# A change to a kernel

A Trainium2 kernel in raw Bass. Each change is traced through the code before it is run; then its result is given, and at the end why.

## The inputs

From the reference program:

~~~python
kernel_name = 'mk_macaron_d1_jaxref_r4_2db4b9'
_drawn_inputs = setup_inputs
def setup_inputs(seed: int=0):
    np.random.seed(seed)
    _w = jnp.asarray
    def _L0_attn_setup():
        import jax, jax.numpy as jnp
        import numpy as np
        import math
        DIM = 256
        ATTN_DIM = 256
        B, S = (2, 1024)
        key = jax.random.key(seed)
        k1, k2, k3 = jax.random.split(key, 3)
        x = jax.random.normal(k1, (B, S, DIM), dtype=jnp.float32)
        W_qkv = jax.random.normal(k2, (3 * ATTN_DIM, DIM), dtype=jnp.float32) * (1.0 / math.sqrt(DIM))
        b_qkv = jax.random.normal(k3, (3 * ATTN_DIM,), dtype=jnp.float32) * 0.01
        return {'x': x, 'W_qkv': W_qkv, 'b_qkv': b_qkv}
    _L0_attn_in = _L0_attn_setup()
    def _L0_ffn_setup():
        import jax, jax.numpy as jnp
        import numpy as np
        D_MODEL = 256
        D_FF = 512
        NUM_EXPERTS = 16
        TOP_K = 2
        CAPACITY_FACTOR = 1.25
        BATCH, SEQ = (4, 512)
        key = jax.random.key(seed)
        k0, k1, k2, k3 = jax.random.split(key, 4)
        x = jax.random.normal(k0, (BATCH, SEQ, D_MODEL), jnp.float32)
        gate_w = jax.random.normal(k1, (NUM_EXPERTS, D_MODEL), jnp.float32) / np.float32(np.sqrt(D_MODEL))
        w1 = jax.random.normal(k2, (NUM_EXPERTS, D_MODEL, D_FF), jnp.float32) / np.float32(np.sqrt(D_MODEL))
        w2 = jax.random.normal(k3, (NUM_EXPERTS, D_FF, D_MODEL), jnp.float32) / np.float32(np.sqrt(D_FF))
        return {'x': x, 'gate_w': gate_w, 'w1': w1, 'w2': w2}
    _L0_ffn_in = _L0_ffn_setup()
    _d = {'L0_attn_x': _L0_attn_in['x'], 'L0_attn_W_qkv': _L0_attn_in['W_qkv'], 'L0_attn_b_qkv': _L0_attn_in['b_qkv'], 'L0_ffn_gate_w': _L0_ffn_in['gate_w'], 'L0_ffn_w1': _L0_ffn_in['w1'], 'L0_ffn_w2': _L0_ffn_in['w2']}
    _x0 = _d['L0_attn_x']
    _d['L0_attn_x'] = jax.random.normal(jax.random.fold_in(jax.random.key(seed), 1), (8, 1024, 256), dtype=_x0.dtype)
    del _x0
    return _d
def setup_inputs(seed=0):
    import zlib
    import numpy as np
    out = dict(_drawn_inputs(seed))
    spreads = {}
    factors = {}
    for name, (base, spread) in spreads.items():
        noise = np.random.default_rng([zlib.crc32(name.encode()), seed]).standard_normal(out[name].shape)
        drawn = base * np.exp(spread * noise) if base else spread * noise
        out[name] = jnp.asarray(drawn.astype(out[name].dtype))
    for name, factor in factors.items():
        out[name] = (out[name] * factor).astype(out[name].dtype)
    return out
~~~

## The kernel

This version passes the check below. Parts that the changes do not touch are left out, as marked.

~~~python
from contextlib import ExitStack
import numpy as np
import concourse.bass as bass
from concourse import mybir
F32 = mybir.dt.float32
F32R = mybir.dt.float32r
BF16 = mybir.dt.bfloat16
F16 = mybir.dt.float16
I32 = mybir.dt.int32
U32 = mybir.dt.uint32
ALU = mybir.AluOpType
ACT = mybir.ActivationFunctionType
AX = mybir.AxisListType
P = 128
BATCH, SEQ, D = 8, 1024, 256
T = BATCH * SEQ
E, FF, TOPK = 16, 512, 2
CAP = int(1.25 * T * TOPK / E)
DC = D // P
FC = FF // P
TPC = SEQ // P
HALF = TPC // 2
CHUNKS = T // SEQ
TPE = CAP // P
NST = E * TPE
GRP = 2
GPE = TPE // GRP
# ... lines 28 to 34 stand in the diff
BANK = 512
NSLOT = E * CAP
PICKS = TOPK * TPC
NXG = 10
WIDE = 4
NYO = 5
AHEAD = 7
NYB = 8
assert CAP % P == 0 and TPE % GRP == 0 and PAIR % NXG == 0 and PAIR % NYO == 0
def after(eng, sem, n):
    if not (isinstance(n, int) and n <= 0):
        eng.wait_ge(sem, n)
def stand_alone(eng, s):
    eng.sem_inc(s.stood_alone, 1)
def in_turn(eng, first, last, body):
    body(first)
    with eng.Fori(first + 1, last) as i:
        body(i)
    body(last)
# ... lines 54 to 57 left out
def setup_constants(nc, ctx, s, gate_wT):
    def sb(name, shape, dt):
        return ctx.enter_context(nc.sbuf_tensor(name, shape, dt))
    s.ident = sb("ident", [P, P], F32)
# ... lines 62 to 65 left out
    s.iota_tile = sb("iota_tile", [P, NST], F16)
# ... lines 67 to 72 stand in the diff
    s.minus_half = sb("minus_half", [P, TPC], F32)
# ... lines 74 to 76 left out
    s.chosen_by = sb("chosen_by", [P, E], I32)
    s.gather_idx = sb("gather_idx", [P, NST], U32)
    s.scatter_idx = sb("scatter_idx", [P, NST], U32)
    s.pick_slot = sb("pick_slot", [P, CHUNKS * PICKS], U32)
# ... lines 81 to 83 left out
    s.preloaded = ctx.enter_context(nc.semaphore("preloaded"))
    s.psum = ctx.enter_context(nc.psum_tensor("psum", [P, 8 * BANK], F32))
    tmp = ExitStack()
# ... lines 87 to 92 stand in the diff
    s.constants_ok = ctx.enter_context(nc.semaphore("constants_ok"))
    with nc.Block() as block:
# ... lines 95 to 98 left out
        def _(pool):
# ... lines 100 to 105 stand in the diff
                (s.ident_bf, 1.0, ALU.not_equal, -1, 1),
# ... lines 107 to 112 left out
        def _(dve):
            dve.memset(s.ident[:], 0.0).then_inc(filled, 1)
# ... lines 115 to 118 left out
            dve.memset(s.minus_half[:], -0.5)
# ... lines 120 to 126 stand in the diff
            dve.memset(s.chunk_at[:], 0.0)
            dve.tensor_copy(s.spare[:], spare_i[:]).then_inc(s.constants_ok, 1)
# ... lines 129 to 131 left out
def norm_factors(pool, s, mv, vareps, rstd, shift, sem, c):
# ... lines 133 to 142 left out
class Router:
    CHOSEN = 7
    def __init__(self, nc, ctx, s, name, source, rows, banks, last_banks=None, picks=False):
        def sb(n, shape, dt):
            return ctx.enter_context(nc.sbuf_tensor(f"{name}_{n}", shape, dt))
        def sem(n):
            return s.sems.enter_context(nc.semaphore(f"{name}_{n}"))
        self.nc, self.s, self.source, self.banks, self.last_banks = nc, s, source, banks, last_banks
# ... lines 151 to 157 stand in the diff
        self.vareps = sb("vareps", [P, TPC], F32)
        self.rstd = sb("rstd", [P, TPC], F32)
        self.shift = sb("shift", [P, TPC], F32)
# ... lines 161 to 165 left out
        self.idf = sb("idf", [P, TOPK, TPC], F32)
# ... lines 167 to 169 left out
        self.wt = sb("wt", [P, TOPK, TPC], F32)
# ... lines 171 to 177 stand in the diff
        self.rank_i = sb("rank_i", [P, TOPK, TPC], I32)
        self.high = sb("high", [P, TOPK, TPC], I32)
        self.low = sb("low", [P, TOPK, TPC], I32)
        self.lowf = sb("lowf", [P, TOPK, TPC], F32)
        self.over = sb("over", [P, TOPK, TPC], F32)
# ... lines 183 to 197 stand in the diff
        self.chosen_ok = sem("chosen_ok")
# ... lines 199 to 213 stand in the diff
        banks = self.banks_of(c)
        b = banks[u % len(banks)]
        return self.s.psum[:, b * BANK:(b + 1) * BANK]
    def wait_bank(self, pe, u, c):
        banks = self.banks_of(c)
        if banks is self.last_banks:
            return
# ... lines 221 to 227 stand in the diff
        after(sp, self.normed, (c - 1) * TPC + (h + 1) * HALF)
        sp.dma_start(self.xc[:, h * HALF:(h + 1) * HALF, :], self.half(self.source, c, h)).then_inc(self.x_in[h], 16)
# ... lines 230 to 240 stand in the diff
                dve.wait_ge(self.x_in[j // HALF], c * 16 + 16)
            last = dve.bn_stats(self.stats[:, j, :], self.xc[:, j, :])
# ... lines 243 to 252 left out
    def pool_scale(self, pool, c):
        pool.wait_ge(self.meanvar, c + 1)
        norm_factors(pool, self.s, self.mv, self.vareps, self.rstd, self.shift, self.scaled, c)
    def act_norm(self, act, c, tiles=range(TPC)):
# ... lines 257 to 265 stand in the diff
            pe.wait_ge(self.normed, c * TPC + 2 * u + 2)
            self.wait_bank(pe, u, c)
# ... lines 268 to 274 stand in the diff
            after(act, self.logits, c)
        for u in units:
            act.wait_ge(self.turned, c * 4 + u + 1)
            act.activation(self.xnT[:, :, 2 * u * P:(2 * u + 2) * P],
                           self.bank(u, c).rearrange("p (d t) -> p d t", d=DC), ACT.Copy).then_inc(self.read[u], 1)
# ... lines 280 to 314 left out
        def link(ins):
            self.links += 1
            ins.then_inc(self.chain, 1)
            dve.wait_ge(self.chain, c * self.CHAIN + self.links)
        return link
    def dve_largest(self, dve, c):
        self.links = 0
        link = self.dve_link(dve, c)
# ... lines 323 to 330 left out
    def dve_choose(self, dve, c):
        link = self.dve_link(dve, c)
# ... lines 333 to 339 left out
        link(dve.reciprocal(self.rsum[:], self.sum2[:]))
        if self.picks:
# ... lines 342 to 348 stand in the diff
            self.oh[:].rearrange("p k j e -> p (k j) e"),
            s.iota_e[:].unsqueeze(1).to_broadcast([P, TOPK * TPC, E]),
            self.idf[:].rearrange("p k j -> p (k j)").unsqueeze(2).to_broadcast([P, TOPK * TPC, E]), ALU.is_equal))
        dve.tensor_tensor(self.chosen[:], self.oh[:, 0], self.oh[:, 1], ALU.add).then_inc(self.chosen_ok, 1)
        assert self.links == self.CHOSEN
    def pool_gates(self, pool, c):
        pool.wait_ge(self.chain, c * self.CHAIN + self.CHOSEN)
        pool.tensor_tensor(
            self.gt[:].rearrange("p k j e -> p (k j) e"), self.oh[:].rearrange("p k j e -> p (k j) e"),
# ... lines 358 to 366 stand in the diff
        after(pe, self.carried, c)
        self.wait_bank(pe, 5, c)
        n = TPC * E
        bank = self.bank(5, c)
# ... lines 371 to 377 left out
    def dve_place(self, dve, c):
        link = self.dve_link(dve, c)
# ... lines 380 to 382 left out
        for k in range(TOPK):
            last = dve.tensor_tensor(self.rk[:, k], self.oh[:, k], counts, ALU.mult)
        last.then_inc(self.read[5], 1)
        dve.wait_ge(self.read[5], c + 1)
        with self.nc.allow_low_precision("counts up to TPC per partition, exact in bfloat16"):
            dve.tensor_reduce(self.taken[:], self.chosen[:].rearrange("p j e -> p e j"), AX.X, ALU.add)
        link(dve.tensor_reduce(self.rank[:].rearrange("p k j -> p (k j)"),
# ... lines 390 to 406 stand in the diff
        if 0 in tiles:
            after(dve, self.listed, c)
        for j in tiles:
            dve.tensor_scalar(self.onehot_row[:, j, 0, :], s.iota_tile[:, 0:P], self.lowf[:, 0, j:j + 1],
                              None, ALU.is_equal)
            for k in range(TOPK):
                dve.tensor_scalar(self.onehot_tile[:, j, k, :], s.iota_tile[:], self.tilef[:, k, j:j + 1],
                                  s.token[:, j:j + 1], ALU.is_equal, ALU.mult).then_inc(self.onehots, 1)
    def pool_onehots(self, pool, c):
        pool.wait_ge(self.chain, c * self.CHAIN + self.CHAIN)
        after(pool, self.listed, c)
        stand_alone(pool, self.s)
        for j in range(TPC):
            pool.tensor_scalar(self.onehot_row[:, j, 1, :], self.s.iota_tile[:, 0:P],
                               self.lowf[:, 1, j:j + 1], None, ALU.is_equal).then_inc(self.row_onehots, 1)
    def pe_list(self, pe, c):
        self.wait_bank(pe, 6, c)
        n = TPC * TOPK
        for i in range(n):
            j, k = i // TOPK, i % TOPK
            pe.wait_ge(self.onehots, c * n + i + 1)
            if k == 1:
                pe.wait_ge(self.row_onehots, c * TPC + j + 1)
            last = pe.matmul(self.bank(6, c)[:, 0:NST], self.onehot_row[:, j, k, :], self.onehot_tile[:, j, k, :],
                             start=(i == 0), stop=(i == n - 1))
        last.then_inc(self.listed, 1)
# ... lines 433 to 436 left out
    def dve_list(self, dve, c):
        s = self.s
        dve.wait_ge(self.listed, c + 1)
        found = self.bank(6, c)[:, 0:NST]
        dve.tensor_scalar(self.taken_slot[:], found, 1.0, s.chunk_at[:, 0:1], ALU.min, ALU.mult)
        dve.tensor_tensor(s.slots[:], found, s.slots[:], ALU.add).then_inc(self.read[6], 1)
        dve.wait_ge(self.read[6], c + 1)
# ... lines 444 to 449 stand in the diff
        base = CHUNKS * self.CHAIN
        n = 0
        def link(ins):
            nonlocal n
# ... lines 454 to 461 stand in the diff
        link(dve.scalar_tensor_tensor(tok[:], s.slots[:], -1.0, emp[:], ALU.add, ALU.add))
        dve.tensor_copy(s.scatter_idx[:], tok[:])
        dve.memset(s.carry[:], 0.0)
        dve.memset(s.chunk_at[:], 0.0)
        link(dve.memset(s.slots[:], 0.0))
def route_phase(nc, s, name, source):
    with ExitStack() as ctx:
        r = Router(nc, ctx, s, name, source, s.rows1, banks=list(range(7)), picks=True)
        scratch = [ctx.enter_context(nc.sbuf_tensor(f"{name}_fin{i}", [P, NST], F32)) for i in range(3)]
        spare_zeroed = ctx.enter_context(nc.semaphore(f"{name}_spare_zeroed"))
        end = CHUNKS - 1
# ... lines 473 to 483 left out
                def step(c):
                    if there(c, 2):
                        r.load(sp, c + 2, 0)
                        r.load(sp, c + 2, 1)
                    if there(c, 1):
                        r.store_rows(sp, c + 1)
# ... lines 490 to 508 left out
                def step(c):
                    if there(c, 2):
                        r.pool_scale(pool, c + 2)
                    r.pool_onehots(pool, c)
# ... lines 513 to 517 left out
                def step(c):
                    if there(c, 1):
                        r.act_turn(act, c + 1)
                        r.act_exp(act, c + 1)
                    if there(c, 2):
                        r.act_norm(act, c + 2)
# ... lines 524 to 529 left out
                def step(c):
                    r.dve_largest(dve, c)
                    if not (isinstance(c, int) and c == 0):
                        r.dve_list(dve, c - 1)
                    r.dve_choose(dve, c)
                    if there(c, 2):
                        r.dve_stats(dve, c + 2)
                    r.dve_place(dve, c)
                    r.dve_onehots(dve, c)
# ... lines 539 to 545 left out
                def step(c):
                    if there(c, 1):
                        r.pe_gate_start(pe, c + 1)
                    r.pe_rank(pe, c)
                    if there(c, 1):
                        r.pe_gate_end(pe, c + 1)
                    else:
                        r.pe_count(pe)
                    r.pe_list(pe, c)
# ... lines 555 to 558 left out
def expert_phase(nc, s, name, rows, stream=None):
    with ExitStack() as ctx:
        def sb(n, shape, dt):
            return ctx.enter_context(nc.sbuf_tensor(f"{name}_{n}", shape, dt))
        def sem(n):
            return s.sems.enter_context(nc.semaphore(f"{name}_{n}"))
# ... lines 565 to 571 left out
        xg = [sb(f"xg{i}", [P, GRP, width], F32) for i in range(NXG)]
# ... lines 573 to 575 left out
        hh = [sb(f"hh{i}", [P, FC, GT], F32R) for i in range(2)]
# ... lines 577 to 589 stand in the diff
# ... lines 590 to 595 left out
        scattered = [sem(f"scattered{i}") for i in range(NYO)]
# ... lines 597 to 600 left out
        end = NPAIR - 1
        def ahead(i, j, n, part):
            if j + n < PAIR:
                part(i, j + n)
            elif i is not end:
                part(i + 1, j + n - PAIR)
        with nc.Block() as block:
            @block.sync
            def _(sp):
                def load(e, p):
                    after(sp, w_split, e * 4 - 4)
                    w1 = s.w1[bass.ds(e * D, D), :].rearrange("(c p) f -> p c f", p=P)
# ... lines 613 to 641 stand in the diff
                    b = j % NXG
                    after(pool, weighted, (i * PAIR + j + 1 - NXG) * GRP)
                    stand_alone(pool, s)
                    for t in range(GRP):
                        k = (j % GPE) * GRP + t
                        pool.indirect_dma_start(
                            xg[b][:, t, :], None, rows[:, :],
                            bass.IndirectOffsetOnAxis(gidx[j // GPE][:, k:k + 1], axis=0),
                        ).then_inc(gathered[b], 16)
                def scatter(i, j):
                    b = j % NYO
# ... lines 653 to 662 stand in the diff
                    for q in gathered[w * GPE:(w + 1) * GPE]:
# ... lines 664 to 692 stand in the diff
            def _(pe):
# ... lines 694 to 704 left out
                def small(bank, sem):
                    pe.matmul(bank[:, 0:E], s.ones_bf[:], s.ident_bf[:, 0:E], start=True, stop=True).then_inc(sem, 1)
# ... lines 707 to 713 stand in the diff
                                k = d * GRP + t
                                last = pe.transpose(px[j % 2][:, k * P:(k + 1) * P],
# ... lines 716 to 722 stand in the diff
                def mm_up(i, j):
                    def some(tiles):
                        p, w, n_rows = j % 2, j // GPE, tiles * P
                        pe.wait_ge(x_lo, i * PAIR + j + 1)
# ... lines 727 to 775 left out
                chosen_by = [None, None]
# ... lines 777 to 781 left out
            def _(act):
# ... lines 783 to 787 left out
                def gelu(i, j):
                    p = j % 2
                    for q in range(2):
                        act.wait_ge(up, (i * PAIR + j) * 2 + q + 1)
# ... lines 792 to 795 left out
# ... lines 796 to 802 stand in the diff
                        return
                    after(act, scattered[y], (i * 2 + j // NYO) * 16 * GRP)
                    for t in range(GRP):
                        act.activation(yo[y][:, t, :], po[j % 2][:, t * D:(t + 1) * D], ACT.Copy,
                                       scale=xg[b][:, t, bass.ds(i * 2 + D + w, 1)]).then_inc(weighted, 1)
                def body(i):
# ... lines 809 to 859 left out
def attention_phase(nc, s, name):
    with ExitStack() as ctx:
        def sb(n, shape, dt):
            return ctx.enter_context(nc.sbuf_tensor(f"{name}_{n}", shape, dt))
        def sem(n):
            return s.sems.enter_context(nc.semaphore(f"{name}_{n}"))
# ... lines 866 to 873 left out
        shift = sb("shift", [P, TPC], F32)
# ... lines 875 to 890 left out
# ... lines 891 to 897 stand in the diff
# ... lines 898 to 904 left out
        normed = sem("normed")
# ... lines 906 to 924 left out
        bank = [psum[:, i * BANK:(i + 1) * BANK] for i in range(8)]
# ... lines 926 to 929 left out
        end = BATCH - 1
# ... lines 931 to 944 left out
        def bodies(eng, body):
            for b in range(BATCH):
# ... lines 947 to 954 stand in the diff
                def load_xa(b):
                    after(sp, normed, b * TPC)
                    for h in range(2):
                        after(sp, x1_out[h], b * 16)
                        sp.dma_start(xa[:, h * HALF:(h + 1) * HALF, :], r.half(s.x, b, h)).then_inc(xa_in[h], 16)
# ... lines 960 to 962 left out
                def load_xr(b, h):
                    after(sp, summed, (b - 1) * TPC + (h + 1) * HALF)
                    sp.wait_ge(x1_out[h], b * 16 + 16)
                    sp.dma_start(xr[:, h * HALF:(h + 1) * HALF, :], r.half(s.x1, b, h)).then_inc(xr_in[h], 16)
                def store_x2(b, h):
                    sp.wait_ge(summed, b * TPC + (h + 1) * HALF)
                    sp.dma_start(r.half(s.out, b, h), x2[:, h * HALF:(h + 1) * HALF, :]).then_inc(x2_out[h], 16)
                def body(b):
                    load_xr(b, 1)
# ... lines 972 to 986 stand in the diff
                with nc.allow_non_contiguous_dma("a bias per partition, once"):
# ... lines 988 to 995 left out
                for b in range(1, BATCH):
                    body(b)
# ... lines 998 to 1007 stand in the diff
                    pool.wait_ge(meanvar, b + 1)
                    norm_factors(pool, s, mv, vareps, rstd, shift, scaled, b)
                def bias(b, h):
                    pool.wait_ge(xr_in[h], b * 16 + 16)
                    rows = slice(h * HALF, (h + 1) * HALF)
# ... lines 1013 to 1024 left out
                def body(b):
# ... lines 1026 to 1033 left out
                    else:
# ... lines 1035 to 1052 stand in the diff
                    for u in units:
                        pe.wait_ge(normed, b * TPC + 2 * u + 2)
# ... lines 1055 to 1124 left out
                def body(b):
# ... lines 1126 to 1129 left out
                    for i in range(TPC):
                        turn_p(b, i)
                        if routed(b) and i == 5:
# ... lines 1133 to 1140 stand in the diff
                            r.pe_turn(pe, b - 1, [i - 1])
# ... lines 1142 to 1152 left out
                pe.wait_ge(w_ok, 3)
# ... lines 1154 to 1164 stand in the diff
                    if 0 in tiles:
                        act.wait_ge(scaled, b * NORM_STEPS + NORM_STEPS)
                        after(act, x_turned, b * XT)
                    for j in tiles:
                        act.activation(xan[:, j, :], xa[:, j, :], ACT.Identity, bias=shift[:, j:j + 1],
                                       scale=rstd[:, j:j + 1]).then_inc(normed, 1)
# ... lines 1171 to 1240 left out
            def _(dve):
                def combine(b, u):
                    pair = (2 * u, 2 * u + 1)
                    dve.wait_ge(xa_in[u * 2 // HALF], b * 16 + 16)
                    for k in range(TOPK):
                        first = b * PICKS + 4 * u + 2 * k
                        dve.wait_ge(y_in[first % NYB // 2], (first // NYB + 1) * 32)
                        for j in pair:
                            g, at = first + j % 2, b * PICKS + k * TPC + j
                            last = dve.scalar_tensor_tensor(xa[:, j, :], yb[g % NYB][:], s.pick_wt[:, at:at + 1],
# ... lines 1251 to 1319 left out
                def body(b):
                    for u in range(PROJ_V):
                        low_v(b, [u])
# ... lines 1323 to 1338 stand in the diff
                            norm_stats(b + 1, range((i - 3) * HALF, (i - 2) * HALF))
# ... lines 1340 to 1349 left out
                    if b is not end:
                        low_qk(b + 1, range(0, 4))
# ... lines 1352 to 1366 stand in the diff
                norm_mean_var(0)
                dve.wait_ge(w_in, 16 * 3)
                dve.tensor_scalar(bqk[:, 0:DC], bqk[:, 0:DC], SCALE, None, ALU.mult)
                dve.tensor_scalar(raw_w[:, :, 0:D], raw_w[:, :, 0:D], SCALE, None, ALU.mult).then_inc(w_ok, 1)
# ... lines 1371 to 1373 left out
                dve.tensor_tensor(wl[:], raw_w[:], wh[:].bitcast(F32), ALU.subtract).then_inc(w_ok, 1)
# ... lines 1375 to 1387 stand in the diff
    s.rows1, s.y1 = rows1, y1
# ... lines 1389 to 1395 left out
def kernel(L0_attn_x, L0_attn_W_qkv, L0_attn_b_qkv, L0_ffn_gate_w, L0_ffn_w1, L0_ffn_w2):
# ... lines 1397 to 1404 left out
        "w2": np.ascontiguousarray(L0_ffn_w2).reshape(E * FF, D),
# ... lines 1406 to 1412 stand in the diff
    out = nc.dram_tensor("out", (T + CAP, D), F32, kind="ExternalOutput").ap()
# ... lines 1414 to 1416 left out
~~~

## The check

Each version is built for the chip and then run in the instruction-level simulator with its race detector on. The run must end, and the outputs must be finite and agree with the reference within bounds. A version can fail by a data race, a semaphore race, a deadlock, NaN or inf, wrong values, a read of memory that it has not written, or a refusal by the build. The simulator fills memory that was never written with NaN and refuses most reads of bytes that still belong to an earlier tile.

## Change 1, to the kernel above

~~~diff
--- before.py
+++ after.py
@@ -28,7 +28,8 @@
 GT = GRP * P
 PAIR = 2 * GPE
 NPAIR = E // 2
-ROW = D + E
+ROW = 288
+TOKEN = D + E
 EPS = 1e-5
 SCALE = 1.0 / 16.0
 MASKED = -1e30
@@ -67,6 +68,7 @@
     s.gw_in = ctx.enter_context(nc.semaphore("const_gw_in"))
     s.iota_e = sb("iota_e", [P, E], F32)
     s.token = sb("token", [P, TPC], F32)
+    s.lost = sb("lost", [P, PICKS], F32)
     s.spare = sb("spare", [P, NST], F32)
     s.gw = sb("gw", [P, DC, E], F32)
     s.zeros = sb("zeros", [P, D], F32)
@@ -87,6 +89,7 @@
     iota_i = tmp.enter_context(nc.sbuf_tensor("iota_i", [P, NST], I32))
     spare_i = tmp.enter_context(nc.sbuf_tensor("spare_i", [P, NST], I32))
     token_i = tmp.enter_context(nc.sbuf_tensor("token_i", [P, TPC], I32))
+    lost_i = tmp.enter_context(nc.sbuf_tensor("lost_i", [P, PICKS], I32))
     filled = ctx.enter_context(nc.semaphore("const_filled"))
     iotas = ctx.enter_context(nc.semaphore("const_iotas"))
     s.stood_alone = ctx.enter_context(nc.semaphore("stood_alone"))
@@ -100,6 +103,7 @@
             pool.iota(iota_i[:], [[1, NST]], base=0, channel_multiplier=0).then_inc(iotas, 1)
             pool.iota(spare_i[:], [[0, E], [P, TPE]], base=T + 1, channel_multiplier=1).then_inc(iotas, 1)
             pool.iota(token_i[:], [[P, TPC]], base=1, channel_multiplier=1).then_inc(iotas, 1)
+            pool.iota(lost_i[:], [[P, PICKS]], base=NSLOT, channel_multiplier=1).then_inc(iotas, 1)
             pool.wait_ge(filled, 5)
             for m, fill, op, step, mult in (
                 (s.ident, 1.0, ALU.not_equal, -1, 1),
@@ -120,7 +124,8 @@
             dve.memset(s.zeros[:], 0.0)
             dve.memset(s.carry[:], 0.0)
             dve.memset(s.slots[:], 0.0)
-            dve.wait_ge(iotas, 3)
+            dve.wait_ge(iotas, 4)
+            dve.tensor_copy(s.lost[:], lost_i[:])
             dve.tensor_copy(s.iota_tile[:], iota_i[:])
             dve.tensor_copy(s.iota_e[:], iota_i[:, 0:E])
             dve.tensor_copy(s.token[:], token_i[:])
@@ -151,7 +156,10 @@
         self.rows, self.picks = rows, picks
         self.CHAIN = 13 if picks else 11
         self.xc = sb("xc", [P, TPC, D], F32)
-        self.xn = sb("xn", [P, TPC, D], F32)
+        if picks:
+            self.xn = [sb("xn", [P, TPC, D], F32)] * 2
+        else:
+            self.xn = [sb(f"xn{q}", [P, TPC, ROW], F32) for q in range(2)]
         self.xnT = sb("xnT", [P, DC, SEQ], F32)
         self.stats = sb("stats", [P, TPC, 6], F32)
         self.mv = sb("mv", [P, TPC, 2], F32)
@@ -171,7 +179,6 @@
         self.oh = sb("oh", [P, TOPK, TPC, E], F32)
         self.chosen = sb("chosen", [P, TPC, E], BF16)
         self.gt = sb("gt", [P, TOPK, TPC, E], F32)
-        self.gate = sb("gate", [P, TPC, E], F32)
         self.taken = sb("taken", [P, E], BF16)
         self.rk = sb("rk", [P, TOPK, TPC, E], F32)
         self.rank = sb("rank", [P, TOPK, TPC], F32)
@@ -183,15 +190,19 @@
         self.tile1 = sb("tile1", [P, TOPK, TPC], F32)
         self.tilef = sb("tilef", [P, TOPK, TPC], F32)
         self.at_slot = sb("at_slot", [P, TOPK, TPC], F32)
-        self.onehot_row = sb("onehot_row", [P, TPC, TOPK, P], F16)
-        self.onehot_tile = sb("onehot_tile", [P, TPC, TOPK, NST], F16)
-        self.taken_slot = sb("taken_slot", [P, NST], F32)
+        if picks:
+            self.onehot_row = sb("onehot_row", [P, TPC, TOPK, P], F16)
+            self.onehot_tile = sb("onehot_tile", [P, TPC, TOPK, NST], F16)
+            self.taken_slot = sb("taken_slot", [P, NST], F32)
+        else:
+            self.to_slot = sb("to_slot", [P, PICKS], U32)
         self.x_in = [sem(f"x_in{h}") for h in range(2)]
         self.stat = sem("stat")
         self.meanvar = sem("meanvar")
         self.scaled = sem("scaled")
         self.normed = sem("normed")
-        self.xn_out = sem("xn_out")
+        if picks:
+            self.xn_out = sem("xn_out")
         self.turned = sem("turned")
         self.logits = sem("logits")
         self.chain = sem("chain")
@@ -199,15 +210,19 @@
         if not picks:
             self.gate_parts = sem("gate_parts")
             self.gate_ok = sem("gate_ok")
-            self.gate_out = sem("gate_out")
+            self.padded = sem("padded")
+            self.sent = [sem(f"sent{q}") for q in range(2)]
         self.ranked = sem("ranked")
-        self.onehots = sem("onehots")
-        self.row_onehots = sem("row_onehots")
-        self.listed = sem("listed")
-        self.added = sem("added")
+        if picks:
+            self.onehots = sem("onehots")
+            self.row_onehots = sem("row_onehots")
+            self.listed = sem("listed")
+            self.added = sem("added")
         self.carried = sem("carried")
         self.counted = sem("counted")
         self.read = [sem(f"read{u}") for u in range(7)]
+    def xn_of(self, c):
+        return self.xn[0 if self.picks else c % 2]
     def banks_of(self, c):
         return self.last_banks if self.last_banks and isinstance(c, int) and c == CHUNKS - 1 else self.banks
     def bank(self, u, c):
@@ -221,7 +236,7 @@
         if len(banks) == 1 and u > 0:
             after(pe, self.read[u - 1], c + 1)
         else:
-            after(pe, self.read[u if len(banks) > 1 else 6], c)
+            after(pe, self.read[u if len(banks) > 1 else 5], c)
     def half(self, dram, c, h):
         return dram[bass.ds(c * SEQ + h * HALF * P, HALF * P), :].rearrange("(j p) d -> p j d", p=P)
     def load(self, sp, c, h):
@@ -230,11 +245,7 @@
     def store_rows(self, sp, c):
         sp.wait_ge(self.normed, c * TPC + TPC)
         dst = self.rows[bass.ds(c * SEQ, SEQ), 0:D]
-        sp.dma_start(dst.rearrange("(j p) d -> p j d", p=P), self.xn[:]).then_inc(self.xn_out, 16)
-    def store_gates(self, sp, c):
-        sp.wait_ge(self.gate_ok, c + 1)
-        dst = self.rows[bass.ds(c * SEQ, SEQ), D:ROW]
-        sp.dma_start(dst.rearrange("(j p) d -> p j d", p=P), self.gate[:]).then_inc(self.gate_out, 16)
+        sp.dma_start(dst.rearrange("(j p) d -> p j d", p=P), self.xn[0][:]).then_inc(self.xn_out, 16)
     def dve_stats(self, dve, c, tiles=range(TPC)):
         for j in tiles:
             if j % HALF == 0:
@@ -257,9 +268,12 @@
         if 0 in tiles:
             act.wait_ge(self.scaled, c * NORM_STEPS + NORM_STEPS)
             after(act, self.turned, c * 4)
-            after(act, self.xn_out, c * 16)
+            if self.picks:
+                after(act, self.xn_out, c * 16)
+            elif c > 1:
+                act.wait_ge(self.sent[c % 2], c // 2 * 16 * PICKS)
         for j in tiles:
-            act.activation(self.xn[:, j, :], self.xc[:, j, :], ACT.Identity, bias=self.shift[:, j:j + 1],
+            act.activation(self.xn_of(c)[:, j, 0:D], self.xc[:, j, :], ACT.Identity, bias=self.shift[:, j:j + 1],
                            scale=self.rstd[:, j:j + 1]).then_inc(self.normed, 1)
     def pe_turn(self, pe, c, units=range(4)):
         for u in units:
@@ -268,7 +282,7 @@
             bank = self.bank(u, c)
             for k in range(4):
                 d, j = k // 2, 2 * u + k % 2
-                last = pe.transpose(bank[:, k * P:(k + 1) * P], self.xn[:, j, d * P:(d + 1) * P], self.s.ident[:])
+                last = pe.transpose(bank[:, k * P:(k + 1) * P], self.xn_of(c)[:, j, d * P:(d + 1) * P], self.s.ident[:])
             last.then_inc(self.turned, 1)
     def act_turn(self, act, c, units=range(4)):
         if 0 in units:
@@ -342,7 +356,7 @@
             wt = s.pick_wt[:, bass.ds(c * PICKS, PICKS)].rearrange("p (k j) -> p k j", k=TOPK)
         else:
             wt = self.wt[:]
-            after(dve, self.gate_ok, c)
+            after(dve, self.gate_parts, c)
         dve.scalar_tensor_tensor(wt, self.top[:, :, 0:TOPK].rearrange("p j k -> p k j"), 0.5,
                                  self.rsum[:].unsqueeze(1).to_broadcast([P, TOPK, TPC]), ALU.mult, ALU.mult)
         link(dve.tensor_tensor(
@@ -358,9 +372,21 @@
             self.wt[:].rearrange("p k j -> p (k j)").unsqueeze(2).to_broadcast([P, TOPK * TPC, E]),
             ALU.mult).then_inc(self.gate_parts, 1)
         pool.wait_ge(self.gate_parts, c + 1)
-        after(pool, self.gate_out, c * 16)
         stand_alone(pool, self.s)
-        pool.tensor_tensor(self.gate[:], self.gt[:, 0], self.gt[:, 1], ALU.add).then_inc(self.gate_ok, 1)
+        pool.tensor_tensor(self.xn_of(c)[:, :, D:TOKEN], self.gt[:, 0], self.gt[:, 1], ALU.add)
+        pool.tensor_scalar(self.xn_of(c)[:, :, TOKEN:TOKEN + 1].bitcast(U32), self.s.token[:].unsqueeze(2),
+                           float(c * SEQ - 1), None, ALU.add).then_inc(self.gate_ok, 1)
+    def pool_send(self, pool, c):
+        pool.wait_ge(self.gate_ok, c + 1)
+        pool.wait_ge(self.padded, 2)
+        pool.wait_ge(self.chain, c * self.CHAIN + self.CHAIN)
+        pool.wait_ge(self.normed, (c + 1) * TPC)
+        for g in range(PICKS):
+            k, j = g // TPC, g % TPC
+            pool.indirect_dma_start(
+                self.rows[:, :], bass.IndirectOffsetOnAxis(self.to_slot[:, g:g + 1], axis=0),
+                self.xn_of(c)[:, j, :], None,
+            ).then_inc(self.sent[c % 2], 16)
     def pe_rank(self, pe, c):
         s = self.s
         pe.wait_ge(self.chosen_ok, c + 1)
@@ -390,17 +416,24 @@
                                self.rk[:].rearrange("p k j e -> p (k j) e"), AX.X, ALU.add))
         dve.tensor_tensor(s.carry[:], s.carry[:], self.taken[:], ALU.add).then_inc(self.carried, 1)
         dve.tensor_scalar(self.over[:], self.rank[:], float(CAP), 1000.0, ALU.is_ge, ALU.mult)
+        if not self.picks:
+            link(dve.scalar_tensor_tensor(self.at_slot[:], self.idf[:], float(CAP), self.rank[:], ALU.mult, ALU.add))
+            link(dve.scalar_tensor_tensor(self.at_slot[:], self.over[:], 1000.0, self.at_slot[:], ALU.mult, ALU.add))
+            for q in range(2):
+                after(dve, self.sent[q], (c + 1 - q) // 2 * 16 * PICKS)
+            link(dve.tensor_tensor(self.to_slot[:], self.at_slot[:].rearrange("p k j -> p (k j)"), s.lost[:], ALU.min))
+            assert self.links == self.CHAIN
+            return
         link(dve.tensor_copy(self.rank_i[:], self.rank[:]))
         dve.tensor_scalar(self.high[:], self.rank_i[:], 7, None, ALU.arith_shift_right)
         dve.scalar_tensor_tensor(self.tile1[:], self.idf[:], float(TPE), self.over[:], ALU.mult, ALU.add)
         link(dve.tensor_scalar(self.low[:], self.rank_i[:], P - 1, None, ALU.bitwise_and))
         dve.tensor_copy(self.lowf[:], self.low[:])
         link(dve.tensor_tensor(self.tilef[:], self.high[:], self.tile1[:], ALU.add))
-        if self.picks:
-            link(dve.scalar_tensor_tensor(self.at_slot[:], self.idf[:], float(CAP), self.rank[:], ALU.mult, ALU.add))
-            link(dve.scalar_tensor_tensor(self.at_slot[:], self.over[:], 1000.0, self.at_slot[:], ALU.mult, ALU.add))
-            dve.tensor_scalar(s.pick_slot[:, bass.ds(c * PICKS, PICKS)].rearrange("p (k j) -> p k j", k=TOPK),
-                              self.at_slot[:], float(NSLOT), None, ALU.min)
+        link(dve.scalar_tensor_tensor(self.at_slot[:], self.idf[:], float(CAP), self.rank[:], ALU.mult, ALU.add))
+        link(dve.scalar_tensor_tensor(self.at_slot[:], self.over[:], 1000.0, self.at_slot[:], ALU.mult, ALU.add))
+        dve.tensor_scalar(s.pick_slot[:, bass.ds(c * PICKS, PICKS)].rearrange("p (k j) -> p k j", k=TOPK),
+                          self.at_slot[:], float(NSLOT), None, ALU.min)
         assert self.links == self.CHAIN
     def dve_onehots(self, dve, c, tiles=range(TPC)):
         s = self.s
@@ -444,6 +477,9 @@
         dve.tensor_scalar(s.chunk_at[:], s.chunk_at[:], float(SEQ), None, ALU.add)
         dve.tensor_tensor(s.slots[:], s.slots[:], self.taken_slot[:], ALU.add).then_inc(self.added, 1)
         dve.wait_ge(self.added, c + 1)
+    def dve_counted(self, dve):
+        dve.wait_ge(self.counted, 1)
+        dve.tensor_copy(self.s.chosen_by[:], self.bank(5, CHUNKS - 1)[:, BANK - E:BANK])
     def dve_finish(self, dve, scratch):
         s = self.s
         tok, gat, emp = scratch
@@ -454,8 +490,7 @@
             n += 1
             ins.then_inc(self.chain, 1)
             dve.wait_ge(self.chain, base + n)
-        dve.wait_ge(self.counted, 1)
-        dve.tensor_copy(s.chosen_by[:], self.bank(5, CHUNKS - 1)[:, BANK - E:BANK])
+        self.dve_counted(dve)
         dve.tensor_scalar(gat[:], s.slots[:], -1.0, 0.0, ALU.add, ALU.max)
         link(dve.scalar_tensor_tensor(emp[:], s.slots[:], 0.0, s.spare[:], ALU.is_equal, ALU.mult))
         dve.tensor_copy(s.gather_idx[:], gat[:])
@@ -577,13 +612,18 @@
         hl = [sb(f"hl{i}", [P, FC, GT], F32R) for i in range(2)]
         yo = [sb(f"yo{i}", [P, GRP, D], F32) for i in range(NYO)]
         half = GPE * GRP
-        gidx = [sb(f"gidx{i}", [P, half], U32) for i in range(2)]
-        sidx = [sb(f"sidx{i}", [P, half], U32) for i in range(2)]
+        per_group = 16 * GRP if stream is None else 16
+        first = stream is None
+        if first:
+            gidx = [sb(f"gidx{i}", [P, half], U32) for i in range(2)]
+            empty = sb("empty", [P, TPE, ROW], F32)
         w_in = [sem(f"w_in{i}") for i in range(2)]
         w_split = sem("w_split")
         gathered = [sem(f"gathered{i}") for i in range(NXG)]
-        gidx_ok = sem("gidx_ok")
-        sidx_ok = sem("sidx_ok") if stream is not None else None
+        if first:
+            gidx_ok = sem("gidx_ok")
+            blank = sem("blank")
+            emptied = sem("emptied")
         turned = sem("turned")
         x_hi = sem("x_hi")
         x_lo = sem("x_lo")
@@ -613,29 +653,44 @@
                     w2 = s.w2[bass.ds(e * FF, FF), :].rearrange("(c p) d -> p c d", p=P)
                     sp.dma_start(raw1[p][:], w1).then_inc(w_in[p], 16)
                     sp.dma_start(raw2[p][:], w2).then_inc(w_in[p], 16)
-                def step(i):
-                    load(i * 2, 0)
-                    load(i * 2 + 1, 1)
+                def take(i, j):
+                    after(sp, scattered[j % NYO], (i * 2 + j // NYO + 1 - NXG // NYO) * 16 * GRP)
+                    sp.dma_start(xg[j % NXG][:], rows[bass.ds((i * PAIR + j) * GT, GT), :].rearrange(
+                        "(t p) d -> p t d", p=P)).then_inc(gathered[j % NXG], 16)
+                def clear(e):
+                    sp.dma_start(s.rows[bass.ds(e * CAP, CAP), :].rearrange("(t p) d -> p t d", p=P),
+                                 empty[:]).then_inc(emptied, 16)
                 def store(i, j):
                     sp.wait_ge(weighted, (i * PAIR + j + 1) * GRP)
                     sp.dma_start(s.y1[bass.ds((i * PAIR + j) * GT, GT), :].rearrange("(t p) d -> p t d", p=P),
                                  yo[j % NYO][:]).then_inc(scattered[j % NYO], 16)
                 def body(i):
                     for j in range(PAIR):
-                        store(i, j)
+                        if first:
+                            store(i, j)
+                        else:
+                            ahead(i, j, AHEAD, take)
+                        if j % GPE == 2 and first:
+                            clear(i * 2 + j // GPE)
                         if j == 0 and i is not end:
                             load(i * 2 + 2, 0)
                         if j == GPE and i is not end:
                             load(i * 2 + 3, 1)
-                sp.wait_ge(gathered[1], 16 * GRP)
-                load(1, 1)
-                if stream is None:
+                if first:
+                    sp.wait_ge(gathered[1], 16 * GRP)
+                    load(1, 1)
+                    sp.wait_ge(blank, 1)
                     in_turn(sp, 0, end, body)
                     for q in scattered:
                         sp.wait_ge(q, 16 * NPAIR * PAIR // NYO)
+                    sp.wait_ge(emptied, 16 * E)
                 else:
-                    with sp.Fori(1, NPAIR) as i:
-                        step(i)
+                    for j in range(2):
+                        take(0, j)
+                    load(1, 1)
+                    for j in range(2, AHEAD):
+                        take(0, j)
+                    in_turn(sp, 0, end, body)
             @block.gpsimd
             def _(pool):
                 def gather(i, j):
@@ -653,10 +708,9 @@
                     pool.wait_ge(weighted, (i * PAIR + j + 1) * GRP)
                     stand_alone(pool, s)
                     for t in range(GRP):
-                        k = (j % GPE) * GRP + t
                         pool.indirect_dma_start(
                             stream[:, :],
-                            bass.IndirectOffsetOnAxis(sidx[j // GPE][:, k:k + 1], axis=0),
+                            bass.IndirectOffsetOnAxis(xg[j % NXG][:, t, TOKEN:TOKEN + 1].bitcast(U32), axis=0),
                             yo[b][:, t, :], None, compute_op=ALU.add,
                         ).then_inc(scattered[b], 16)
                 def gather_columns(i, w):
@@ -664,29 +718,33 @@
                         after(pool, q, i * 16 * GRP)
                     pool.tensor_copy(gidx[w][:], s.gather_idx[:, bass.ds((i * 2 + w) * half, half)]).then_inc(gidx_ok, 1)
                     pool.wait_ge(gidx_ok, i * 2 + w + 1)
-                def scatter_columns(i, w):
+                def scatters_landed(i, w):
                     for q in scattered:
                         after(pool, q, (i * 2 + w) * 16 * GRP)
-                    pool.tensor_copy(sidx[w][:], s.scatter_idx[:, bass.ds((i * 2 + w) * half, half)]).then_inc(sidx_ok, 1)
-                    pool.wait_ge(sidx_ok, i * 2 + w + 1)
                 def body(i):
                     for j in range(PAIR):
+                        if not first:
+                            if j % GPE == 0:
+                                scatters_landed(i, j // GPE)
+                            scatter(i, j)
+                            continue
                         if (j + AHEAD) % PAIR == GPE and (i is not end or j + AHEAD < PAIR):
                             gather_columns(i + (j + AHEAD) // PAIR, 1)
                         if (j + AHEAD) % PAIR == 0 and i is not end:
                             gather_columns(i + 1, 0)
                         ahead(i, j, AHEAD, gather)
-                        if stream is not None:
-                            if j % GPE == 0:
-                                scatter_columns(i, j // GPE)
-                            scatter(i, j)
-                gather_columns(0, 0)
-                for j in range(AHEAD):
-                    if j == GPE:
-                        gather_columns(0, 1)
-                    gather(0, j)
+                if first:
+                    gather_columns(0, 0)
+                    for j in range(AHEAD):
+                        if j == GPE:
+                            gather_columns(0, 1)
+                        gather(0, j)
+                    pool.memset(empty[:, :, 0:TOKEN], 0.0)
+                    pool.memset(empty[:, :, TOKEN + 1:ROW], 0.0)
+                    pool.tensor_scalar(empty[:, :, TOKEN:TOKEN + 1].bitcast(U32), s.spare[:, 0:TPE].unsqueeze(2), -1.0,
+                                       None, ALU.add).then_inc(blank, 1)
                 in_turn(pool, 0, end, body)
-                if stream is not None:
+                if not first:
                     for q in scattered:
                         pool.wait_ge(q, E * 16 * GRP)
             @block.tensor
@@ -707,7 +765,7 @@
                 def turn(i, j):
                     def some(tiles):
                         b = j % NXG
-                        pe.wait_ge(gathered[b], (i + 1) * 16 * GRP)
+                        pe.wait_ge(gathered[b], (i + 1) * per_group)
                         after(pe, x_lo, i * PAIR + j - 1)
                         for d in range(DC):
                             for t in range(tiles):
@@ -716,7 +774,7 @@
                                                     xg[b][:, t, d * P:(d + 1) * P], s.ident[:])
                         last.then_inc(turned, 1)
                     def none():
-                        pe.wait_ge(gathered[j % NXG], (i + 1) * 16 * GRP)
+                        pe.wait_ge(gathered[j % NXG], (i + 1) * per_group)
                         pe.wait_ge(x_lo, i * PAIR + j - 1)
                         small(px[j % 2], turned)
                     where_taken(j, some, none)
@@ -796,7 +854,7 @@
                 def weight(i, j):
                     b, y, w = j % NXG, j % NYO, j // GPE
                     act.wait_ge(down, i * PAIR + j + 1)
-                    if stream is None:
+                    if first:
                         after(act, scattered[y], (i * 2 + j // NYO) * 16)
                         act.activation(yo[y][:].rearrange("p t d -> p (t d)"), po[j % 2],
                                        ACT.Copy).then_inc(weighted, GRP)
@@ -891,7 +949,6 @@
         xr = sb("xr", [P, TPC, D], F32)
         x2 = r.xc
         raw_w = sb("raw_w", [P, DC, 3 * D], F32)
-        scratch = [sb(f"fin{i}", [P, NST], F32) for i in range(3)]
         w_in = sem("w_in")
         w_ok = sem("w_ok")
         xa_in = [sem(f"xa_in{h}") for h in range(2)]
@@ -947,8 +1004,6 @@
                 body(b)
         def routed(b):
             return b > 0
-        def listed_in(b):
-            return b > 1
         with nc.Block() as block:
             @block.sync
             def _(sp):
@@ -972,15 +1027,11 @@
                     if b < end:
                         store_x1(b + 1, 0)
                         store_x1(b + 1, 1)
-                    if routed(b):
-                        r.store_rows(sp, b - 1)
                     store_x2(b, 0)
                     if b < end:
                         load_xr(b + 1, 0)
                     if b < end - 1:
                         load_xa(b + 2)
-                    if routed(b):
-                        r.store_gates(sp, b - 1)
                     store_x2(b, 1)
                 load_xa(0)
                 sp.dma_start(raw_w[:], s.wqkvT.rearrange("(c p) e -> p c e", p=P)).then_inc(w_in, 16)
@@ -998,10 +1049,6 @@
                 sp.wait_ge(s.preloaded, 16 * 4)
                 for q in x2_out:
                     sp.wait_ge(q, BATCH * 16)
-                r.store_rows(sp, end)
-                r.store_gates(sp, end)
-                sp.wait_ge(r.xn_out, 16 * CHUNKS)
-                sp.wait_ge(r.gate_out, 16 * CHUNKS)
             @block.gpsimd
             def _(pool):
                 def scale(b):
@@ -1035,18 +1082,22 @@
                         r.pool_scale(pool, b)
                     if routed(b):
                         r.pool_gates(pool, b - 1)
-                        r.pool_onehots(pool, b - 1)
+                        r.pool_send(pool, b - 1)
                     if b < end - 1:
                         gather_y(b + 2, 0)
                 gather_y(0, 0)
                 gather_y(0, 1)
+                for q in range(2):
+                    pool.memset(r.xn[q][:, :, TOKEN + 1:ROW], 0.0).then_inc(r.padded, 1)
                 gather_y(1, 0)
                 scale(0)
                 pool.wait_ge(w_in, 16 * 3)
                 bias(0, 0)
                 bodies(pool, body)
                 r.pool_gates(pool, end)
-                r.pool_onehots(pool, end)
+                r.pool_send(pool, end)
+                for q in range(2):
+                    pool.wait_ge(r.sent[q], CHUNKS // 2 * 16 * PICKS)
             @block.tensor
             def _(pe):
                 def turn_x(b, units=range(XT)):
@@ -1133,8 +1184,6 @@
                             r.pe_logits(pe, b - 1)
                         if i + 2 < TPC:
                             scores(b, i + 2)
-                        if listed_in(b) and i == 0:
-                            r.pe_list(pe, b - 2)
                         if i > 0:
                             mix(b, i - 1)
                         if routed(b) and 1 <= i < 5:
@@ -1154,11 +1203,9 @@
                 qk(0)
                 bodies(pe, body)
                 r.pe_gate_start(pe, end)
-                r.pe_list(pe, end - 1)
                 r.pe_gate_end(pe, end)
                 r.pe_rank(pe, end)
                 r.pe_count(pe)
-                r.pe_list(pe, end)
             @block.scalar
             def _(act):
                 def norm(b, tiles):
@@ -1323,16 +1370,12 @@
                         if u == 1:
                             maximum(b, 0)
                             maximum(b, 1)
-                        if listed_in(b) and u < 3:
-                            r.dve_onehots(dve, b - 2, range(2 + 2 * u, 4 + 2 * u))
                     for i in range(TPC):
                         low_p(b, i)
                         if routed(b) and i == 5:
                             r.dve_largest(dve, b - 1)
                         if i + 2 < TPC:
                             maximum(b, i + 2)
-                        if listed_in(b) and i == 0:
-                            r.dve_list(dve, b - 2)
                         if i > 0:
                             residual(b, i - 1)
                         if i in (3, 4) and b < end:
@@ -1352,15 +1395,12 @@
                         if routed(b):
                             r.dve_place(dve, b - 1)
                         low_qk(b + 1, range(4, PROJ_QK))
-                        if routed(b):
-                            r.dve_onehots(dve, b - 1, range(0, 2))
                     route_stats(b, TPC - 2)
                     residual(b, TPC - 1)
                     route_stats(b, TPC - 1)
                     if b is end:
                         r.dve_choose(dve, b - 1)
                         r.dve_place(dve, b - 1)
-                        r.dve_onehots(dve, b - 1)
                 for u in range(TPC // 2):
                     combine(0, u)
                     norm_stats(0, (2 * u, 2 * u + 1))
@@ -1375,13 +1415,10 @@
                 low_x(0)
                 low_qk(0)
                 bodies(dve, body)
-                r.dve_list(dve, end - 1)
                 r.dve_largest(dve, end)
                 r.dve_choose(dve, end)
                 r.dve_place(dve, end)
-                r.dve_onehots(dve, end)
-                r.dve_list(dve, end)
-                r.dve_finish(dve, scratch)
+                r.dve_counted(dve)
 def macaron(nc, x, wqkvT, bqkv, gate_wT, w1, w2, rows1, rows, y1, x1, out):
     s = Shared()
     s.x, s.wqkvT, s.bqkv, s.w1, s.w2, s.rows, s.x1, s.out = x, wqkvT, bqkv, w1, w2, rows, x1, out
@@ -1406,7 +1443,7 @@
     }
     nc = bacc.Bacc("TRN2", target_bir_lowering=False, num_devices=1)
     aps = {n: nc.dram_tensor(n, a.shape, F32, kind="ExternalInput").ap() for n, a in arrays.items()}
-    rows = nc.dram_tensor("rows", (T, ROW), F32, kind="Internal").ap()
+    rows = nc.dram_tensor("rows", (NSLOT + PICKS * P, ROW), F32, kind="Internal").ap()
     rows1 = nc.dram_tensor("rows1", (T, D), F32, kind="Internal").ap()
     y1 = nc.dram_tensor("y1", (NSLOT + P, D), F32, kind="Internal").ap()
     x1 = nc.dram_tensor("x1", (T, D), F32, kind="Internal").ap()
~~~

### Trace

1. The hunks in order.
   - Constants: `ROW` goes 272 to 288, and `TOKEN` = 272. `s.lost` [P,16] comes from `lost_i`, with `iotas` going 3 to 4.
   - Router: `xn` becomes two [P,8,288] tiles when not `picks`. `gate`, the one-hots and `taken_slot` go, and `to_slot` comes. `xn_out`, `gate_out`, `onehots`, `row_onehots`, `listed` and `added` go for this router; `padded` and `sent[2]` come.
   - `wait_bank`: `read[6]` becomes `read[5]` for a single bank. `act_norm` waits on `sent`. `dve_choose` waits on `gate_parts`.
   - `pool_gates` writes into `xn`, and `pool_send` is new. `dve_place` has a new tail, and `dve_counted` is split off.
   - Expert phase: `empty`, `blank`, `emptied`, `take`, `clear` and `per_group` come. The scatter index is read from `xg`, and `sidx` goes.
   - Attention: row stores, lists, one-hots and `dve_finish` go. DRAM `rows` becomes (NSLOT+2048, 288).

2. Constants. CAP = 1.25·8192·2/16 = 1280, TPE = 10, NSLOT = 20480, PICKS = 16, GPE = 5, PAIR = 10. `lost` is 20480 + 128g + p, at most 20480+1920+127 = 22527. `rows` has 22528 rows, so the index is in bounds. The DVE waits for four iotas before `tensor_copy(s.lost[:], lost_i[:])`, and `constants_ok` comes on a later DVE copy.

3. Chain count. For `picks` false `CHAIN` is 11. The old tail had three links (`rank_i`, `low`, `tilef`). The new one has three (`at_slot`, `at_slot`, `to_slot`), so `assert self.links == self.CHAIN` holds. With `picks` true the order and the five links are unchanged.

4. Slot values. `at_slot = idf*1280 + rank`. A rank at or over CAP gives `over` = 1000, then 1e6 is added, and `min` with `lost` picks a private row. Kept slots are at most 20479. All are integers below 2^24, exact in fp32. Within a chunk the 16 scatters name distinct rows, since `lost` differs in g and p. Chunks reuse the lost rows, so the question is whether those writes are ordered; step 5 answers it.

5. `to_slot` has one buffer. Before writing it for chunk c, the DVE waits `sent[q] >= (c+1-q)//2*256`.
   - c=0: none. c=1: sent[0]≥256, sent[1] none.
   - c=4: sent[0]≥512 (chunks 0,2), sent[1]≥512 (chunks 1,3).
   - c=7: sent[0]≥1024 (0,2,4,6), sent[1]≥768 (1,3,5).
   Each is the full total issued so far, and chunk c's sends wait for the chain that follows. No later increment can help a wait pass. DMAs share the semaphore, but every wait is for the complete sum. The lost rows are ordered by this as well.

6. Can `xn` be overwritten while a send reads it? `act_norm` c=2 waits sent[0]≥256, and c=7 waits sent[1]≥768, covering chunks 1, 3 and 5. The pool's write of `D:TOKEN` comes after the chain of chunk c, itself after the DVE finished `dve_place(c-1)`, which waited for sends c-2. That closes it on both engines. `bodies` unrolls in Python, so `c > 1` and `c // 2` are integers.

7. Are all 288 columns written before a send? 0:256 come from ACT (`normed`), 256:272 from the pool add, 272 from the pool `tensor_scalar` as U32, and 273:288 from the memsets (`padded` ≥ 2). The add has no increment, but `gate_ok` sits on the next pool instruction. Each Q7 core does its share of an instruction before the next, and completion needs all eight cores, so `gate_ok` covers both. Token = 1+p+128j + 1024c − 1, which is the row of the chunk.

8. `gate_ok` to `gate_parts` in `dve_choose`. The DVE next overwrites `wt` and `oh`. Their pool reader is the multiply that carries `gate_parts`. `gt` is touched by the pool alone, which waited on `gate_ok` in the previous send. The weaker wait suffices.

9. Cycle question: DVE `dve_place(b-1)` waits for send(b-2). The pool issues that in body b-1, needing chain of `dve_place(b-2)`, in DVE body b-1. Pool body b may do `pool_scale` first, but nothing in DVE body b before it needs send(b-1). At b=1 there is no wait. No cycle.

10. PSUM. Single bank: unit 0 of chunk c waits `read[5] >= c`, incremented in `dve_place` after reading the ranks. Unit 6 is no longer used here. `dve_counted` still waits for `counted`. Removing `pe_list(end-1)` also drops the PE's wait on the DVE before `pe_gate_end(end)`. `pe_rank(end)` is still held by `carried >= 7`. The logits write of `bank(4, end)`, without a bank wait, could now overlap `dve_place(end-1)` reading the router's single bank. `last_banks` stands on a line left out. The transposes of `pe_gate_start(end)` already ran there without that wait, so disjoint banks are likely but not shown.

11. Space in attention: `xn` 8192 to 18432 is +10240, and `to_slot` and `lost` add 128. Removed are gate 512, one-hots 4096 and 5120, taken_slot 640 and scratch 1920. Net is −1920 bytes. The first expert phase gains `empty`, 11520 bytes, and if `xg` has width ROW, 1280 more. Its printed buffers are far smaller than the limit, though no total can be formed.

12. `empty`: memsets cover 0:272 and 273:288, column 272 is spare−1 = T+128t+p, and `blank` is on the last. SP waits `blank` before the body. `clear` runs at j=2 and j=7, e = 2i and 2i+1, 16 in all. SP waits `emptied` ≥ 256. Attention's sends follow in a later phase. Empty rows scatter to T..T+1279, inside `out` of T+1280 rows and distinct within an expert.

13. `take`: group G reuses the `xg` of G−10. The wait is (2i + j//5 − 1)·32 on `scattered[j%5]`. G−10 is scatter ordinal 2i+j//5−2, so that count includes it. G=7 skips, and i=1, j=0 waits 32, the scatter of group 0. The scatter waited for `weighted`, after PE and ACT reads. `scatters_landed` holds each half until every `scattered` has its full total, so ordinals never mix. `gathered` gains 16 per take, and the PE waits (i+1)·16 by `per_group`.

14. The pool reads the token column of `xg` as index without waiting on `gathered`. It waits `weighted`, which follows `down` and the PE's `gathered` wait, also in `none`. Ordered. The row's gate column D+e is what ACT uses for expert e.

15. SP loads in the second phase: at j=0 the wait is w_split ≥ 8i+4, at j=5 8i+8, with takes already issued through (i,7) and (i+1,2). Splits of experts 2i and 2i+1 need no later group. The last body takes only j=0..2. `take` needs `width` equal to ROW; that line is left out, but the old gather of whole `rows` rows needed the same width.

16. Order weighed. No fault follows from the printed lines. The riskiest new access is the scatter out of the double-buffered `xn` through `to_slot`, closed by the two `sent` waits in `dve_place` and the one in `act_norm`. What remains open is the last chunk's banks from step 10. The forecast is that the version passes.

Verdict before the run: it passes the check (chance of passing: 80 in 100).

### Result

The version passed the check. It also gave the right result on a Trainium2 chip.

## Why change 1 passed

A near version read memory that it had not written, or went out of bounds:

~~~text
RuntimeError: Attempt to read data for sbuf tensor at_route_xn0 (id: 110) accessed memory that's potentially conflicting with
  - m1_w1h0 (line 595, 
~~~

From that version to this one:

~~~diff
--- before.py
+++ after.py
@@ -211,4 +211,5 @@
             self.gate_parts = sem("gate_parts")
             self.gate_ok = sem("gate_ok")
+            self.padded = sem("padded")
             self.sent = [sem(f"sent{q}") for q in range(2)]
         self.ranked = sem("ranked")
@@ -378,4 +379,5 @@
     def pool_send(self, pool, c):
         pool.wait_ge(self.gate_ok, c + 1)
+        pool.wait_ge(self.padded, 2)
         pool.wait_ge(self.chain, c * self.CHAIN + self.CHAIN)
         pool.wait_ge(self.normed, (c + 1) * TPC)
@@ -1086,4 +1088,6 @@
                 gather_y(0, 0)
                 gather_y(0, 1)
+                for q in range(2):
+                    pool.memset(r.xn[q][:, :, TOKEN + 1:ROW], 0.0).then_inc(r.padded, 1)
                 gather_y(1, 0)
                 scale(0)
~~~

The riskiest access is the scatter in `pool_send`. It sends `self.xn_of(c)[:, j, :]`, all 288 columns, while ACT writes `0:D` and the pool writes `D:TOKEN` and column 272. The other 15 columns, 273 to 287, get their only write from `pool.memset(r.xn[q][:, :, TOKEN + 1:ROW], 0.0).then_inc(r.padded, 1)`, once per buffer. `pool.wait_ge(self.padded, 2)` orders both memsets before the first send. No later printed write touches those columns, so one fill serves all eight chunks.

The near version lacks exactly the memsets, that wait and the semaphore. Its message names `at_route_xn0`, the even-chunk buffer, and a conflict with `m1_w1h0`, a tensor of the earlier expert phase. The reader is likely chunk 0's first scatter, though the printed message does not name the instruction. The deciding rule comes from the check's text and the message: most reads of bytes that still belong to an earlier tile are refused, even when they are only padding.

In the next phase `take` copies columns 273 to 287 into `xg` with the rest of the row, but no printed line computes with them. The near version would likely give right values on a chip (not run); the passing version ran correctly there.

The trace in hindsight. The forecast was right. Step 7 decided it: it splits the 288 columns by writer and closes the last 15 with the memsets and `padded`. Recounted: `to_slot` waits of 512 and 512 at chunk 4, 1024 and 768 at chunk 7; 12288 bytes removed against 10368 added; 16 clears giving `emptied` 256; `take` at i=1, j=0 waiting for 32.

Step 10 rested on left-out lines (`last_banks`, the body of `pe_gate_start`), and step 15 on the left-out `width`. The result settles both doubts for this build: no bank conflict was reported, and the row shapes agreed. Step 11 could form no space total; the build found room.

To carry over. When a row is widened with padding and then moved whole by DMA, list the writer of every column range in each buffer, padding included, and find the wait that orders each writer before the first transfer.
